# A change to a kernel

A Trainium2 kernel in Tile for eight cores. Each change is traced through the code before it is run; then its result is given, and at the end why.

## The inputs

From the reference program:

~~~python
kernel_name = 'mk_adj_preln_d4_adj_r2_318d94'
~~~

The reference program's inputs, by name, type and shape, before any split over the cores:

~~~text
x: bfloat16 [2048, 128]
adj: bfloat16 [2048, 2048]
L1_gnn_W: bfloat16 [128, 256]
L1_gnn_b: bfloat16 [128]
L2_gnn_conv_w: bfloat16 [7, 128, 128]
L2_gnn_conv_b: bfloat16 [7, 128]
L2_gnn_pool_w: bfloat16 [3, 128]
L2_gnn_bn_g: bfloat16 [7, 128]
L2_gnn_bn_b: bfloat16 [7, 128]
L3_gnn_weight: bfloat16 [256, 128]
~~~

## The kernel

This version passes the check below. Parts that the changes do not touch are left out, as marked.

~~~python
import numpy as np
import concourse.bass as bass
from concourse import mybir
P = 128
F = 128
NT = 16
R = 256
G = [list(range(8))]
BF = mybir.dt.bfloat16
HF = mybir.dt.float16
F32 = mybir.dt.float32
OP = mybir.AluOpType
AF = mybir.ActivationFunctionType
EPS = 1e-5
TINY = 1e-30
BIG = 1e30
def input_shard_spec():
    return {"x": (("core_a", "core_b", "hbm"), None)}
def kernel(tc, ins, outs):
    nc = tc.nc
    V, S, T, PL = nc.vector, nc.scalar, nc.tensor, nc.gpsimd
    adj, out = ins["adj"], outs[0]
    pid = nc.partition_id()
# ... lines 24 to 29 left out
    tri_np = (jl[:, :, None] < np.arange(R)[None, None, :]).astype(ml_dtypes.bfloat16)
    tri_d = nc.inline_tensor(np.ascontiguousarray(tri_np.transpose(1, 0, 2)).reshape(P, 2 * R), name="tri_tab")
    j5 = np.arange(512).reshape(4, P)
    tri5_np = (TINY * (j5[:, :, None] < np.arange(512)[None, None, :])).astype(ml_dtypes.bfloat16)
# ... lines 34 to 39 stand in the diff
    from contextlib import ExitStack
    with ExitStack() as es:
        pool = es.enter_context(tc.sbuf_pool(name="sb", bufs=1))
        pm = es.enter_context(tc.psum_pool(name="pm", bufs=4))
        pa = es.enter_context(tc.psum_pool(name="pa", bufs=2))
        pt = es.enter_context(tc.psum_pool(name="pt", bufs=2))
        big = es.enter_context(tc.sbuf_pool(name="big", bufs=1))
        cnt = [0]
        def at(shape, dt, nm, off):
            return big.tile(shape, dt, name=nm, offset=off * 1024)
        def shr(shape, dt, tag, bufs=2):
            return pool.tile(shape, dt, name=tag, tag=tag, bufs=bufs)
        def sb(shape, dt=F32, nm="t"):
            cnt[0] += 1
            return pool.tile(shape, dt, name=f"{nm}_{cnt[0]}")
        def ps(n=512):
            return pm.tile([P, 512], F32, name="mm", tag="mm")
        def ag(dst, src, pat="R p f -> S p R f"):
            with tc.collective(replica_groups=G, shared_outs=[dst], sems=1) as cc:
                (recv,) = cc.sems
                inc = cc.remote_dma_broadcast_einops(dst, src, remote_sem=recv, repeat=pat)
                cc.wait_inc(recv, inc, acquire=[dst])
        def a2a(dst, src, pat):
            with tc.collective(replica_groups=G, shared_outs=[dst], sems=1) as cc:
                (recv,) = cc.sems
                inc = cc.remote_dma_broadcast_einops(dst, src, remote_sem=recv, rearrange=pat)
                cc.wait_inc(recv, inc, acquire=[dst])
# ... lines 67 to 74 left out
        idf = sb([P, P], F32, "idf")
# ... lines 76 to 85 left out
        thr = sb([P, NT], F32, "thr")
        nc.sync.dma_start(out=thr[:], in_=thr_d[bass.ds(pid * P, P), :])
        cbc = sb([P, 1], F32, "cbc")
# ... lines 89 to 94 stand in the diff
        Rw = shr([P, 2, 2048], BF, "cmp", 1)
        man = es.enter_context(ExitStack())
        man.enter_context(tc.manual_schedule(engines={E.PE, E.DVE, E.Activation}))
# ... lines 98 to 101 left out
        onesb = sb([P, P], BF, "onesb")
# ... lines 103 to 107 left out
        io16 = sb([P, 1024], HF, "io16")
# ... lines 109 to 111 left out
        def warm(n, w=512):
            p = pt.tile([P, 512], F32, name="tp", tag="tp")
# ... lines 114 to 120 stand in the diff
                V.bn_stats(st[:, h, :], x[:, h, :])
# ... lines 122 to 138 stand in the diff
                    S.copy(d[:, h * P:(h + 1) * P], p[:, h * P:(h + 1) * P])
            return d
        def rowb(col, n, nm):
            rep = shr([P, n, P], F32, "rep2", 1) if n == 2 else at([P, n, P], F32, "rep4", 10)
            V.tensor_copy(rep[:], col.unsqueeze(2).to_broadcast([P, n, P]))
            p = ps()
            for h in range(n):
                T.matmul(p[:, h * P:(h + 1) * P], rep[:, h, :], idf[:], start=True, stop=True)
            d = sb([P, n * P], F32, nm) if n == 2 else at([P, n * P], F32, nm, {"dn2row": 12, "dn3row": 14}[nm])
            S.copy(d[:], p[:, 0:n * P])
            return d
        def diagcol(row, n, nm):
            d = sb([P, n], F32, nm)
            junk = shr([P, P], F32, "junk", 1)
            for h in range(n):
# ... lines 154 to 166 stand in the diff
            r = sb([P, n], F32, "rq")
            S.activation(r[:], src, AF.Sqrt)
            V.reciprocal(dst, r[:])
# ... lines 170 to 175 left out
        idb = sb([P, P], BF, "idb")
        V.tensor_copy(idb[:], idf[:])
        id2b = sb([P, P], BF, "id2b")
        V.tensor_scalar(id2b[:], idf[:], 2.0, None, op0=OP.mult)
        idh = sb([P, P], HF, "idh")
# ... lines 181 to 188 stand in the diff
        for a in range(2):
            T.transpose(tpw[:, a * P:(a + 1) * P], Wf[:, a * P:(a + 1) * P], idf[:])
        WT = sb([P, 2, F], F32, "WT")
        S.copy(WT[:].rearrange("p a f -> p (a f)"), tpw[:, 0:256])
        cs = pt.tile([P, 2], F32, name="tp", tag="tp")
# ... lines 194 to 199 left out
        V.tensor_tensor(inv[:], cs[:], z[:], op=OP.add)
        V.reciprocal(inv[:], inv[:])
# ... lines 202 to 208 stand in the diff
            for t in range(NT):
                mi = T.matmul(m0[:, h * F:(h + 1) * F], Ac[:, t, h * P:(h + 1) * P], h0g[:, t, :], start=t == 0, stop=t == NT - 1)
                if h == 0 and t == 0:
                    gate(nc.sync.dma_start(out=Rw[:], in_=adj[bass.ds(pid * R, R), :].rearrange("(h p) c -> p h c", p=P)), mi)
                    gate(nc.scalar.dma_start(out=cwb[:], in_=ins["L2_gnn_conv_w"][:, :, :].rearrange("k c o -> c k o")), mi)
# ... lines 214 to 220 stand in the diff
            T.matmul(g1p[:, h * F:(h + 1) * F], h1T[:, h * P:(h + 1) * P], WT[:, 1, :], start=True, stop=True)
        V.tensor_scalar(g1[:, 0, :], g1p[:, 0:F], rs1[:, 0:1], None, op0=OP.mult)
        S.activation(g1[:, 1, :], g1p[:, F:2 * F], AF.Copy, scale=rs1[:, 1:2])
        g1g = shr([P, NT, F], HF, "gath")
        ag(g1g[:].rearrange("p (r h) f -> p r (h f)", r=8), g1[:].rearrange("p h f -> p (h f)"))
        for k in range(4):
            tp = pt.tile([P, 4, R], BF, name="tp", tag="tp")
# ... lines 228 to 234 left out
        hxp = ps()
        for h in range(2):
            T.matmul(hxp[:, h * F:(h + 1) * F], h1T[:, h * P:(h + 1) * P], WT[:, 0, :], start=True, stop=True)
# ... lines 238 to 245 stand in the diff
        T.transpose(tpk[:, 0:24], pkf[:], idf[0:24, 0:24])
        cols = sb([P, 24], F32, "cols")
        V.tensor_copy(cols[:], tpk[:, 0:24])
# ... lines 249 to 253 left out
        rsqrt(rn[:], pn[:, 0:3], 3)
        ph = sb([P, 3], F32, "ph")
# ... lines 256 to 281 stand in the diff
                T.matmul(p[:, h * F:(h + 1) * F], xT[:, h * P:(h + 1) * P], w, start=True, stop=True)
            return p
        y0p = xw(h2T, cw[:, 0, :])
# ... lines 285 to 298 left out
        for h in range(2):
            blk = Ac[:, bass.ds(pid * 2 + h, 1), h * P:(h + 1) * P].rearrange("p a b -> p (a b)")
            V.scalar_tensor_tensor(djunk[:], blk, 2.0, idf[:], op0=OP.mult, op1=OP.mult, accum_out=dii[:, h:h + 1])
        warm(4)
        dpp = pt.tile([P, 2], F32, name="tp", tag="tp")
# ... lines 304 to 310 left out
        for h in range(2):
            for e in range(2):
                mi = T.matmul(z0[:, h * P:(h + 1) * P], y0[:, h, e, :], id2b[:], start=(h == 0 and e == 0), stop=False)
        for t in range(NT):
            for e in range(2):
                mi = T.matmul(z0[:, 0:R], y0g[:, t, e, :], AT[:, t, :], start=False, stop=(t == NT - 1 and e == 1))
# ... lines 317 to 324 left out
        def bnstat_ag(xT, n, nm):
            st = sb([P, 6], F32, nm)
            V.bn_stats(st[:], xT)
            sg = sb([P, 8, 6], F32, nm + "g")
            ag(sg[:], st[:])
            mv = sb([P, 2], F32, nm + "mv")
            bi = V.bn_aggr(mv[:], sg[:].rearrange("p r s -> p (r s)"))
            return mv, bi
        def affine(mean, var, k, nm, scale=1.0):
            sd = sb([P, 1], F32, nm + "sd")
            S.activation(sd[:], var, AF.Sqrt, bias=epsc[:, 0:1], scale=scale)
            a = sb([P, 1], F32, nm + "a")
            V.reciprocal(sd[:], sd[:])
            V.tensor_tensor(a[:], cols[:, 7 + k:8 + k], sd[:], op=OP.mult)
            c = sb([P, 1], F32, nm + "c")
            V.scalar_tensor_tensor(c[:], mean, a[:, 0:1], cols[:, 14 + k:15 + k], op0=OP.mult, op1=OP.subtract)
            return a, c
        mv0, bi0 = bnstat_ag(xr0[:], R, "bs0")
        a0, c0 = affine(mv0[:, 0:1], mv0[:, 1:2], 0, "af0")
        x0T = sb([P, R], F32, "x0T")
        V.tensor_scalar(x0T[:], xr0[:], a0[:], c0[:], op0=OP.mult, op1=OP.subtract)
        VT = [0, 1, 2, 3, 4, 5, 6, 7, 8, 9]
        PT_ = [10, 11]
# ... lines 348 to 382 stand in the diff
            for i, t in enumerate(ORD):
                acc(cmp[:, t, :], halfb if t in ST else onesb, last=i == NT - 1)
                if filler and i % 2 == 0:
# ... lines 386 to 417 stand in the diff
        P1b = sb([P, NT, P], HF, "P1b")
        Arow = sb([P, 2048], BF, "Arow")
# ... lines 420 to 439 stand in the diff
            ip = pt.tile([P, 2], F32, name="tp", tag="tp")
            for t in range(NT):
                V.tensor_scalar(P1b[:, t, :], io16[:, 0:P], rkb[:, t:t + 1], None, op0=OP.is_equal)
                T.matmul(ip[:, 0:1], P1b[:, t, :], nid[:, t:t + 1], start=t == 0, stop=t == NT - 1)
            idx = sb([P, 1], mybir.dt.int32, "idx")
            V.tensor_copy(idx[:], ip[:, 0:1])
# ... lines 446 to 457 stand in the diff
                    T.matmul(p[:], ArT[:, t, :], Wg[hf][:, t, :], start=t == 0, stop=t == NT - 1)
# ... lines 459 to 499 stand in the diff
            for h in range(2):
                for t in range(NT):
                    T.matmul(p[:, h:h + 1], lh[:, t, h * P:(h + 1) * P], rhs[:, t:t + 1], start=t == 0, stop=t == NT - 1)
# ... lines 503 to 505 left out
        V.tensor_copy(q1[:], qp[:])
        qall = sb([P, NT], F32, "qall")
# ... lines 508 to 514 stand in the diff
        dg1 = sb([P, 2], F32, "dg1")
        V.tensor_tensor(dg1[:], dgp[:], qe[:], op=OP.add)
        dn1 = sb([P, 2], F32, "dn1")
# ... lines 518 to 524 stand in the diff
            return yg
        def hop2(yg, nm):
            tp_ = ps()
# ... lines 528 to 536 left out
        def hop3(tt, tg, yd):
            zp = ps()
# ... lines 539 to 544 left out
        def ydiag(y, nm):
            yd = sb([P, 2, F], HF, nm)
            for h in range(2):
# ... lines 548 to 575 stand in the diff
        for t in range(NT):
            T.matmul(r2p[:, 0:1], P1b[:, t, :], rk2h[:, t:t + 1], start=t == 0, stop=t == NT - 1)
# ... lines 578 to 582 left out
        blk = Bc[:, bass.ds(pid * P, P)]
        V.tensor_tensor(blk, blk, offd[:], op=OP.mult)
        V.tensor_tensor(blk, blk, idf[:], op=OP.add)
        for k in range(2):
            tp = pt.tile([P, 4, P], HF, name="tp", tag="tp")
            for j in range(4):
                T.transpose(tp[:, j, :], Bc[:, (4 * k + j) * P:(4 * k + j + 1) * P], idh[:])
            if k:
# ... lines 591 to 596 stand in the diff
            V.tensor_scalar(P2c[:, c, :], io16[:, 0:512], r2all[:, c:c + 1], None, op0=OP.is_equal)
            T.matmul(w2sum[:], BcT[:, c, :], P2c[:, c, :], start=c == 0, stop=c == 7)
        W2o = sb([P, 512], HF, "W2o")
        S.copy(W2o[:, 0:256], w2sum[:, 0:256])
# ... lines 601 to 614 stand in the diff
        warm(4)
        dps = ps()
# ... lines 617 to 621 left out
        X = at([P, 8, 64], BF, "X", 56)
        a2a(X[:], D[:].rearrange("p (s f) -> p s f", s=8), "R p S f -> S p R f")
        w2sp = ps()
        def w2sel(q):
# ... lines 626 to 786 stand in the diff
        mv6, _ = bnstat_ag(u6[:], R, "bs6")
        a6, c6 = affine(mv6[:, 0:1], mv6[:, 1:2], 6, "af6")
# ... lines 789 to 817 stand in the diff
~~~

## The check

Each version is built for the chip and then run in the instruction-level simulator with its race detector on. The run must end, and the outputs must be finite and agree with the reference within bounds. A version can fail by a data race, a semaphore race, a deadlock, NaN or inf, wrong values, a read of memory that it has not written, or a refusal by the build. The simulator fills memory that was never written with NaN and refuses most reads of bytes that still belong to an earlier tile. Tile gives a tile its slot at its first write; tiles of one tag take their slots in the order in which the code first writes them, while other ready work may be reordered; a deadlock over slots is found when the kernel is built.

## Change 1, to the kernel above

~~~diff
--- before.py
+++ after.py
@@ -34,6 +34,11 @@
     tri5_d = nc.inline_tensor(np.ascontiguousarray(tri5_np.transpose(1, 0, 2)).reshape(P, 4 * 512), name="tri5_tab")
     cb_np = np.repeat(np.arange(8, dtype=np.float32) * P, P).reshape(8 * P, 1)
     cb_d = nc.inline_tensor(cb_np, name="cb_tab")
+    om_np = np.ones((8, P, 4, 64), np.float32)
+    for c in range(8):
+        for f in range(64):
+            om_np[c, (64 * c + f) % P, (64 * c + f) // P, f] = 0.0
+    om_d = nc.inline_tensor(om_np.reshape(8 * P, 256).astype(ml_dtypes.bfloat16), name="om_tab")
     nid_np = (np.arange(NT)[None, :] * P + np.arange(P)[:, None]).astype(np.float16)
     nid_d = nc.inline_tensor(nid_np, name="nid_tab")
     id_d = nc.inline_tensor(np.eye(P, dtype=np.float32), name="id_tab")
@@ -89,6 +94,8 @@
         nc.sync.dma_start(out=cbc[:], in_=cb_d[bass.ds(pid * P, P), :])
         nid = sb([P, NT], HF, "nid")
         nc.sync.dma_start(out=nid[:], in_=nid_d[:, :])
+        offm = sb([P, 256], BF, "offm")
+        nc.sync.dma_start(out=offm[:], in_=om_d[bass.ds(pid * P, P), :])
         cwb = sb([P, 7, F], BF, "cwb")
         w3b = sb([P, 2, F], BF, "w3b")
         tri = sb([P, 2, R], BF, "tri")
@@ -114,7 +121,7 @@
             for _ in range(n):
                 T.matmul(p[:, 0:w], wjunk[:, 0:P], wjunk[:, 0:w], start=True, stop=True)
         warm(10)
-        def ln(x, nm):
+        def ln(x, nm, dt=F32):
             st = sb([P, 2, 6], F32, nm + "st")
             mv = sb([P, 2, 2], F32, nm + "mv")
             for h in range(2):
@@ -122,17 +129,17 @@
                 V.bn_aggr(mv[:, h, :], st[:, h, :])
             sd = sb([P, 2], F32, nm + "sd")
             S.activation(sd[:], mv[:, :, 1], AF.Sqrt, bias=epsc[:, 0:1], scale=1.0)
-            c = shr([P, 2, F], F32, "lnn", 2)
+            c = shr([P, 2, F], F32, "lnn", 2) if dt == F32 else sb([P, 2, F], dt, nm + "c")
             for h in range(2):
                 V.tensor_scalar(c[:, h, :], x[:, h, :], mv[:, h, 0:1], 0.0, op0=OP.subtract, op1=OP.max)
             rs = sb([P, 2], F32, nm + "rs")
             V.reciprocal(rs[:], sd[:])
             return c, rs
-        def trans_f32(src, nm, n=2):
-            p = ps()
-            d = sb([P, n * P], F32, nm)
-            for h in range(n):
-                T.transpose(p[:, h * P:(h + 1) * P], src[:, h, :], idf[:])
+        def trans(src, nm, dt=F32):
+            p = ps() if dt == F32 else pt.tile([P, 2 * P], dt, name="tp", tag="tp")
+            d = sb([P, 2 * P], dt, nm)
+            for h in range(2):
+                T.transpose(p[:, h * P:(h + 1) * P], src[:, h, :], idf[:] if dt == F32 else idh[:])
                 if h % 2:
                     V.tensor_copy(d[:, h * P:(h + 1) * P], p[:, h * P:(h + 1) * P])
                 else:
@@ -154,13 +161,13 @@
                 V.scalar_tensor_tensor(junk[:], row[:, h * P:(h + 1) * P], 1.0, idf[:], op0=OP.mult, op1=OP.mult,
                                        accum_out=d[:, h:h + 1])
             return d
-        def dnorm(dst, src, n):
+        def dnorm(dst, src, n, add=0.0):
             m = sb([P, n], F32, "dm")
-            V.tensor_scalar(m[:], src, TINY, None, op0=OP.max)
+            V.tensor_scalar(m[:], src, add, TINY, op0=OP.add, op1=OP.max)
             r = sb([P, n], F32, "dr")
             S.activation(r[:], m[:], AF.Sqrt)
             g = sb([P, n], F32, "dg")
-            V.tensor_scalar(g[:], src, 0.0, None, op0=OP.is_gt)
+            V.tensor_scalar(g[:], src, add, 0.0, op0=OP.add, op1=OP.is_gt)
             V.reciprocal(r[:], r[:])
             V.tensor_tensor(dst, g[:], r[:], op=OP.mult)
         def rsqrt(dst, src, n):
@@ -181,8 +188,6 @@
         V.tensor_copy(idh[:], idf[:])
         offd = sb([P, P], F32, "offd")
         V.tensor_scalar(offd[:], idf[:], -1.0, 1.0, op0=OP.mult, op1=OP.add)
-        bth = sb([P, NT], F32, "bth")
-        V.tensor_scalar(bth[:], thr[:], 0.0, 0.5, op0=OP.is_gt, op1=OP.subtract)
         Wf = sb([P, 256], F32, "Wf")
         V.tensor_copy(Wf[:], Wb[:])
         tpw = ps()
@@ -202,7 +207,7 @@
         nz = sb([P, 2], F32, "nz")
         V.tensor_scalar(nz[:], z[:], -1.0, 1.0, op0=OP.mult, op1=OP.add)
         V.tensor_tensor(inv[:], inv[:], nz[:], op=OP.mult)
-        warm(6)
+        warm(3)
         x1 = sb([P, 2, F], F32, "x1")
         m0 = ps()
         for h in range(2):
@@ -214,7 +219,7 @@
             V.scalar_tensor_tensor(x1[:, h, :], m0[:, h * F:(h + 1) * F], inv[:, h:h + 1], xb[:, h, :], op0=OP.mult, op1=OP.add)
         AT = sb([P, NT, R], BF, "AT")
         c1_, rs1 = ln(x1, "l1")
-        h1T = trans_f32(c1_, "h1T")
+        h1T = trans(c1_, "h1T")
         g1p = ps()
         g1 = sb([P, 2, F], HF, "g1")
         for h in range(2):
@@ -238,8 +243,22 @@
         hx = sb([P, 2, F], F32, "hx")
         for h in range(2):
             V.scalar_tensor_tensor(hx[:, h, :], hxp[:, h * F:(h + 1) * F], rs1[:, h:h + 1], bL1[:], op0=OP.mult, op1=OP.add)
+        rjunk = at([P, 2048], BF, "rjunk", 40)
+        dg0 = sb([P, 2], F32, "dg0")
+        V.tensor_scalar(rjunk[:], Rw[:, 1, :], 1.0, None, op0=OP.mult, op1=OP.add, accum_out=dg0[:, 1:2])
+        S.activation(rjunk[:], Rw[:, 0, :], AF.Copy, accum_out=dg0[:, 0:1])
+        m1 = ps()
+        t1 = sb([P, 2, F], F32, "t1")
+        x2 = sb([P, 2, F], F32, "x2")
+        for h in range(2):
+            for t in range(NT):
+                T.matmul(m1[:, h * F:(h + 1) * F], AT[:, t, h * P:(h + 1) * P], g1g[:, t, :], start=t == 0, stop=t == NT - 1)
+            V.tensor_tensor(t1[:, h, :], m1[:, h * F:(h + 1) * F], hx[:, h, :], op=OP.add)
+            V.scalar_tensor_tensor(x2[:, h, :], t1[:, h, :], 0.0, x1[:, h, :], op0=OP.max, op1=OP.add)
         cw = sb([P, 7, F], F32, "cw")
         S.copy(cw[:], cwb[:])
+        cwh = sb([P, 7, F], HF, "cwh")
+        PL.tensor_copy(cwh[:], cwb[:])
         pkf = sb([24, F], F32, "pkf")
         V.tensor_copy(pkf[:], pk[:])
         tpk = ps()
@@ -256,26 +275,15 @@
         V.tensor_tensor(ph[:], cols[:, 21:24], rn[:], op=OP.mult)
         prep = sb([P, 3, P], F32, "prep")
         V.tensor_copy(prep[:], ph[:].unsqueeze(2).to_broadcast([P, 3, P]))
-        m1 = ps()
-        t1 = sb([P, 2, F], F32, "t1")
-        x2 = sb([P, 2, F], F32, "x2")
-        for h in range(2):
-            for t in range(NT):
-                T.matmul(m1[:, h * F:(h + 1) * F], AT[:, t, h * P:(h + 1) * P], g1g[:, t, :], start=t == 0, stop=t == NT - 1)
-            V.tensor_tensor(t1[:, h, :], m1[:, h * F:(h + 1) * F], hx[:, h, :], op=OP.add)
-            V.scalar_tensor_tensor(x2[:, h, :], t1[:, h, :], 0.0, x1[:, h, :], op0=OP.max, op1=OP.add)
-        rjunk = at([P, 2048], BF, "rjunk", 40)
-        dg0 = sb([P, 2], F32, "dg0")
-        for h in range(2):
-            S.activation(rjunk[:], Rw[:, h, :], AF.Copy, accum_out=dg0[:, h:h + 1])
-        warm(8)
+        bth = sb([P, NT], F32, "bth")
+        V.tensor_scalar(bth[:], thr[:], 0.0, 0.5, op0=OP.is_gt, op1=OP.subtract)
+        warm(4)
         c2_, rs2 = ln(x2, "l2")
-        V.tensor_scalar(dg0[:], dg0[:], 2.0, None, op0=OP.add)
         dn0 = sb([P, 2], F32, "dn0")
-        dnorm(dn0[:], dg0[:], 2)
+        dnorm(dn0[:], dg0[:], 2, 2.0)
         rd2 = sb([P, 2], F32, "rd2")
         V.tensor_tensor(rd2[:], rs2[:], dn0[:], op=OP.mult)
-        h2T = trans_f32(c2_, "h2T")
+        h2T = trans(c2_, "h2T")
         def xw(xT, w, n=2):
             p = ps()
             for h in range(n):
@@ -348,35 +356,27 @@
         ST = [12, 13, 14, 15]
         ORD = [0, 1, 12, 2, 10, 3, 13, 4, 5, 14, 6, 7, 11, 15, 8, 9]
         OFFS = 64.0 * len(ST)
-        def rank_dist(srow, scol, nm, filler=None, loads=None, mid=None):
+        def rank_dist(srow, scol, nm, filler=None, pre=None):
             sall = sb([P, NT], F32, nm + "sall")
             ag(sall[:].rearrange("p (r h) -> p r h", r=8), scol[:])
             tie = shr([P, 2, R], BF, "tie", 1)
             for h in range(2):
                 V.scalar_tensor_tensor(tie[:, h, :], srow[:], scol[:, h:h + 1], tri[:, h, :], op0=OP.is_equal, op1=OP.mult)
-            if mid:
-                mid()
-            rp = ps()
+            if pre:
+                pre()
             rc = ps()
-            first = [True]
-            def acc(x, lh, last=False):
-                T.matmul(rp[:, 0:R], lh[:], x, start=first[0], stop=last)
+            def acc(x, lh, first=False, last=False):
                 for h in range(2):
-                    T.matmul(rc[:, h:h + 1], x[:, h * P:(h + 1) * P], lh[:, 0:1], start=first[0] and h == 0, stop=last and h == 1)
-                first[0] = False
-            for h in range(2):
-                acc(tie[:, h, :], onesb)
-            if filler:
-                filler(3)
+                    T.matmul(rc[:, h:h + 1], x[:, h * P:(h + 1) * P], lh[:, 0:1], start=first and h == 0, stop=last and h == 1)
+            for h in range(2):
+                acc(tie[:, h, :], onesb, first=h == 0)
             cmp = shr([P, NT, R], BF, "cmp", 1)
             sg = shr([P, 2, R], F32, "sgn", 1)
             for t in PT_:
                 PL.tensor_scalar(cmp[:, t, :], srow[:], sall[:, t:t + 1], thr[:, t:t + 1], op0=OP.subtract, op1=OP.is_lt)
-            for t in ORD:
+            for i, t in enumerate(ORD):
                 if t in VT:
-                    ci = V.tensor_scalar(cmp[:, t, :], srow[:], sall[:, t:t + 1], thr[:, t:t + 1], op0=OP.subtract, op1=OP.is_lt)
-                    if t == 0 and loads:
-                        loads(ci)
+                    V.tensor_scalar(cmp[:, t, :], srow[:], sall[:, t:t + 1], thr[:, t:t + 1], op0=OP.subtract, op1=OP.is_lt)
                 elif t in ST:
                     S.activation(sg[:, t % 2, :], srow[:], AF.Sign, bias=sall[:, t:t + 1], scale=-1.0)
                     S.activation(cmp[:, t, :], sg[:, t % 2, :], AF.Sign, bias=bth[:, t:t + 1], scale=1.0)
@@ -386,32 +386,26 @@
                     filler(1)
             rcol = sb([P, 2], F32, nm + "rcol")
             V.tensor_scalar(rcol[:], rc[:, 0:2], OFFS, None, op0=OP.add)
-            return rp, rcol
+            return rcol
         sp0 = ps()
         T.matmul(sp0[:, 0:R], prep[:, 0, :], x0T[:], start=True, stop=True)
         srow0 = sb([P, R], F32, "srow0")
         S.copy(srow0[:], sp0[:, 0:R])
         scol0 = diagcol(srow0, 2, "scol0")
         y1p = xw(x0T, cw[:, 1, :])
-        rp1, rcol1 = rank_dist(srow0, scol0, "rk1")
+        rcol1 = rank_dist(srow0, scol0, "rk1")
         rk1 = sb([P, NT], F32, "rk1all")
         ag(rk1[:].rearrange("p (r h) -> p r h", r=8), rcol1[:])
         val1 = sb([P, 2], F32, "val1")
         S.activation(val1[:], scol0[:], AF.Tanh)
         S.activation(tinyc[:], epsc[:], AF.Sqrt)
-        mrow = sb([P, R], F32, "mrow")
-        V.tensor_scalar(mrow[:], rp1[:, 0:R], 1024.0 - OFFS, None, op0=OP.is_lt)
         mcol = sb([P, 2], F32, "mcol")
         V.tensor_scalar(mcol[:], rcol1[:], 1024.0, None, op0=OP.is_lt)
-        vm1 = sb([P, 2], F32, "vm1")
-        V.tensor_tensor(vm1[:], val1[:], mcol[:], op=OP.mult)
-        y1v = sb([P, 2, F], F32, "y1v")
-        for h in range(2):
-            V.tensor_scalar(y1v[:, h, :], y1p[:, h * F:(h + 1) * F], vm1[:, h:h + 1], None, op0=OP.mult)
-        negrow = sb([P, R], F32, "negrow")
-        V.tensor_scalar(negrow[:], mrow[:], BIG, -BIG, op0=OP.mult, op1=OP.add)
+        P1o = sb([P, 2, 1024], HF, "P1o")
+        for h in range(2):
+            V.tensor_scalar(P1o[:, h, :], io16[:], rcol1[:, h:h + 1], None, op0=OP.is_equal)
         mall = sb([P, NT], HF, "mall")
-        mi = V.tensor_scalar(mall[:], rk1[:], 1024.0, None, op0=OP.is_lt)
+        V.tensor_scalar(mall[:], rk1[:], 1024.0, None, op0=OP.is_lt)
         P1 = at([P, NT, 1024], HF, "P1", 0)
         Wg = [at([P, NT, 512], HF, "Wg%d" % k, 32 + 16 * k) for k in range(2)]
         Wo = [sb([P, 2, 512], HF, "Wo%d" % k) for k in range(2)]
@@ -420,20 +414,24 @@
         ArT = sb([P, NT, P], BF, "ArT")
         Bc = sb([P, 1024], HF, "Bc")
         BcT = sb([P, 8, P], HF, "BcT")
+        def pgen():
+            for hf in range(2):
+                for t in range(NT):
+                    V.tensor_scalar(P1[:, t, hf * 512:hf * 512 + 512], io16[:, hf * 512:hf * 512 + 512], rk1[:, t:t + 1],
+                                    None, op0=OP.is_equal)
+                    yield
         def wgen():
             for hf in range(2):
-                pp = [pa.tile([P, 512], F32, name="a2", tag="a2") for _ in range(2)]
                 cs_ = slice(hf * 512, hf * 512 + 512)
-                for t in range(NT):
-                    V.tensor_scalar(P1[:, t, cs_], io16[:, cs_], rk1[:, t:t + 1], None, op0=OP.is_equal)
-                    for h in range(2):
-                        T.matmul(pp[h][:], AT[:, t, h * P:(h + 1) * P], P1[:, t, cs_], start=t == 0, stop=t == NT - 1)
+                for h in range(2):
+                    pp = pa.tile([P, 512], F32, name="a2", tag="a2")
+                    T.matmul(pp[:], id2b[:], P1o[:, h, cs_], start=True, stop=False)
+                    for t in range(NT):
+                        T.matmul(pp[:], AT[:, t, h * P:(h + 1) * P], P1[:, t, cs_], start=False, stop=t == NT - 1)
+                        if t % 2:
+                            yield
+                    S.copy(Wo[hf][:, h, :], pp[:])
                     yield
-                P1o = shr([P, 2, 512], HF, "P1o", 1)
-                for h in range(2):
-                    V.tensor_scalar(P1o[:, h, :], io16[:, cs_], rcol1[:, h:h + 1], None, op0=OP.is_equal)
-                    V.scalar_tensor_tensor(Wo[hf][:, h, :], P1o[:, h, :], 2.0, pp[h][:], op0=OP.mult, op1=OP.add)
-                yield
         def ggen():
             rkb = sb([P, NT], F32, "rkb")
             V.tensor_scalar(rkb[:], rk1[:], cbc[:, 0:1], None, op0=OP.subtract)
@@ -446,12 +444,6 @@
             PL.indirect_dma_start(out=Arow[:], out_offset=None, in_=adj[:, :],
                                   in_offset=bass.IndirectOffsetOnAxis(ap=idx[:, 0:1], axis=0))
         def bgen():
-            for k in range(2):
-                tp = pt.tile([P, 8, P], BF, name="tp", tag="tp")
-                for j in range(8):
-                    T.transpose(tp[:, j, :], Arow[:, (8 * k + j) * P:(8 * k + j + 1) * P], idb[:])
-                S.copy(ArT[:, 8 * k:8 * k + 8, :], tp[:])
-                yield
             for hf in range(2):
                 p = pa.tile([P, 512], F32, name="a2", tag="a2")
                 for t in range(NT):
@@ -459,41 +451,47 @@
                     if t % 2:
                         yield
                 S.copy(Bc[:, hf * 512:hf * 512 + 512], p[:])
-        wg, bg = wgen(), bgen()
+                yield
+        def atrans():
+            for k in range(2):
+                tp = pt.tile([P, 8, P], BF, name="tp", tag="tp")
+                for j in range(8):
+                    T.transpose(tp[:, j, :], Arow[:, (8 * k + j) * P:(8 * k + j + 1) * P], idb[:])
+                if k:
+                    V.tensor_copy(ArT[:, 8 * k:8 * k + 8, :], tp[:])
+                else:
+                    S.copy(ArT[:, 8 * k:8 * k + 8, :], tp[:])
+        pg, wg, bg = pgen(), wgen(), bgen()
         def fill(g, n):
             for _ in range(n):
                 if next(g, 1) == 1:
                     return
-        def ag_w(hf):
-            ag(Wg[hf][:].rearrange("p (r h) f -> p r (h f)", r=8), Wo[hf][:].rearrange("p h f -> p (h f)"))
-        def masked_bn(zp, dnrow, msk, k, cntn, nm, n=R, dist=True, mid=None):
+        def ag_w(hf, h):
+            ag(Wg[hf][:].rearrange("p (r h) f -> p h r f", r=8)[:, h], Wo[hf][:, h, :])
+        def masked_bn(zp, dnrow, msk2, k, nm, n=R, dist=True, mid=None):
             u = shr([P, n], F32, "u256", 1) if n == R else at([P, n], F32, "u512", 16)
             V.tensor_tensor(u[:], zp, dnrow, op=OP.mult)
             xr = shr([P, n], F32, "xr256", 1) if n == R else at([P, n], F32, "xr512", 18)
-            S.activation(xr[:], u[:], AF.Relu, bias=cols[:, k:k + 1], scale=1.0)
+            V.tensor_scalar(xr[:], u[:], cols[:, k:k + 1], 0.0, op0=OP.add, op1=OP.max)
             xm = shr([P, n], F32, "xm256", 1) if n == R else at([P, n], F32, "xm512", 20)
-            st = sb([P, 2], F32, nm + "st")
-            V.scalar_tensor_tensor(xm[:], xr[:], 1.0, msk, op0=OP.mult, op1=OP.mult, accum_out=st[:, 0:1])
-            S.activation(u[:], xm[:], AF.Square, accum_out=st[:, 1:2])
+            V.tensor_tensor(xm[:], xr[:], msk2, op=OP.mult)
+            st = sb([P, 6], F32, nm + "st")
+            V.bn_stats(st[:], xm[:])
+            mv = sb([P, 2], F32, nm + "mv")
             if dist:
-                sg = sb([P, 8, 2], F32, nm + "sg")
+                sg = sb([P, 8, 6], F32, nm + "sg")
                 ag(sg[:], st[:])
                 if mid:
                     mid()
-                sm = sb([P, 2], F32, nm + "sm")
-                V.tensor_reduce(out=sm[:], in_=sg[:].rearrange("p r s -> p s r"), axis=mybir.AxisListType.X, op=OP.add)
+                V.bn_aggr(mv[:], sg[:].rearrange("p r s -> p (r s)"))
             else:
-                sm = st
-            mq = sb([P, 2], F32, nm + "mq")
-            V.tensor_scalar(mq[:], sm[:], 1.0 / cntn, None, op0=OP.mult)
-            m2 = sb([P, 1], F32, nm + "m2")
-            V.tensor_tensor(m2[:], mq[:, 0:1], mq[:, 0:1], op=OP.mult)
-            var = sb([P, 1], F32, nm + "var")
-            V.tensor_tensor(var[:], mq[:, 1:2], m2[:], op=OP.subtract)
-            V.tensor_scalar(var[:], var[:], 0.0, None, op0=OP.max)
-            a, c = affine(mq[:, 0:1], var[:], k, nm)
+                V.bn_aggr(mv[:], st[:])
+            nv = sb([P, 1], F32, nm + "nv")
+            V.scalar_tensor_tensor(nv[:], mv[:, 0:1], mv[:, 0:1], mv[:, 1:2], op0=OP.mult, op1=OP.subtract)
+            V.tensor_scalar(nv[:], nv[:], 0.0, None, op0=OP.min)
+            a, c = affine(mv[:, 0:1], nv[:], k, nm, scale=-0.5)
             xT = sb([P, n], F32, nm + "xT") if n == R else at([P, n], F32, nm + "xT", 22)
-            V.tensor_scalar(xT[:], xm[:], a[:], c[:], op0=OP.mult, op1=OP.subtract)
+            V.tensor_scalar(xT[:], xr[:], a[:], c[:], op0=OP.mult, op1=OP.subtract)
             return xT
         def colsum(lh, rhs):
             p = pt.tile([P, 2], F32, name="tp", tag="tp")
@@ -508,7 +506,10 @@
         ag(qall[:].rearrange("p (r h) -> p r h", r=8), q1[:])
         qe = sb([P, 2], F32, "qe")
         V.scalar_tensor_tensor(qe[:], q1[:], 2.0, e2[:], op0=OP.mult, op1=OP.add)
-        fill(wg, 4)
+        vm1 = sb([P, 2], F32, "vm1")
+        V.tensor_tensor(vm1[:], val1[:], mcol[:], op=OP.mult)
+        fill(pg, 5)
+        fill(wg, 2)
         qh = sb([P, NT], HF, "qh")
         V.tensor_copy(qh[:], qall[:])
         dgp = colsum(AT, qh)
@@ -518,7 +519,7 @@
         dnorm(dn1[:], dg1[:], 2)
         y1 = sb([P, 2, F], HF, "y1")
         for h in range(2):
-            V.tensor_scalar(y1[:, h, :], y1v[:, h, :], dn1[:, h:h + 1], None, op0=OP.mult)
+            V.tensor_scalar(y1[:, h, :], y1p[:, h * F:(h + 1) * F], vm1[:, h:h + 1], dn1[:, h:h + 1], op0=OP.mult, op1=OP.mult)
         def hop1(y, nm):
             yg = shr([P, NT, F], HF, "gath")
             ag(yg[:].rearrange("p (r h) f -> p r (h f)", r=8), y[:].rearrange("p h f -> p (h f)"))
@@ -548,28 +549,52 @@
                 V.tensor_scalar(yd[:, h, :], y[:, h, :], e2[:, h:h + 1], None, op0=OP.mult)
             return yd
         y1g = hop1(y1, "y1")
+        fill(pg, 11)
+        fill(wg, 7)
+        dn1row = rowb(dn1[:], 2, "dn1row")
+        mrow = rowb(mcol[:], 2, "mrow")
         yd1 = ydiag(y1, "yd1")
-        dn1row = rowb(dn1[:], 2, "dn1row")
         dm1 = sb([P, 2], F32, "dm1")
         V.tensor_tensor(dm1[:], dn1[:], mcol[:], op=OP.mult)
-        fill(wg, 6)
+        fill(wg, 2)
+        fill(pg, 5)
         tt1, t1g = hop2(y1g, "y1")
+        ag_w(0, 0)
         fill(wg, 7)
-        ag_w(0)
+        ggen()
+        ag_w(0, 1)
+        fill(pg, 11)
+        negrow = sb([P, R], F32, "negrow")
+        V.tensor_scalar(negrow[:], mrow[:], BIG, -BIG, op0=OP.mult, op1=OP.add)
+        mrow2 = sb([P, R], F32, "mrow2")
+        V.tensor_scalar(mrow2[:], mrow[:], 2.0, None, op0=OP.mult)
         z1 = hop3(tt1, t1g, yd1)
-        x1T = masked_bn(z1[:, 0:R], dn1row[:], mrow[:], 1, 1024.0, "b1", mid=lambda: (fill(wg, 7), ggen()))
+        fill(wg, 9)
+        def mid1():
+            ag_w(1, 0)
+            fill(wg, 8)
+        x1T = masked_bn(z1[:, 0:R], dn1row[:], mrow2[:], 1, "b1", mid=mid1)
         sp1 = ps()
         T.matmul(sp1[:, 0:R], prep[:, 1, :], x1T[:], start=True, stop=True)
+        fill(wg, 1)
         srow1 = sb([P, R], F32, "srow1")
         V.tensor_tensor(srow1[:], sp1[:, 0:R], mrow[:], op=OP.mult)
         V.tensor_tensor(srow1[:], srow1[:], negrow[:], op=OP.add)
         scol1 = diagcol(srow1, 2, "scol1")
         val2 = sb([P, 2], F32, "val2")
-        rp2, rcol2 = rank_dist(srow1, scol1, "rk2", filler=lambda n: fill(bg, n), mid=lambda: (fill(wg, 1000), ag_w(1)))
+        def pre2():
+            ag_w(1, 1)
+            atrans()
+        rcol2 = rank_dist(srow1, scol1, "rk2", filler=lambda n: fill(bg, n), pre=pre2)
+        rk2 = sb([P, NT], F32, "rk2all")
+        ag(rk2[:].rearrange("p (r h) -> p r h", r=8), rcol2[:])
+        fill(bg, 1)
         S.activation(val2[:], scol1[:], AF.Tanh)
         S.activation(tinyc[:], epsc[:], AF.Sqrt)
-        rk2 = sb([P, NT], F32, "rk2all")
-        ag(rk2[:].rearrange("p (r h) -> p r h", r=8), rcol2[:])
+        w2p = xw(x1T, cw[:, 2, :])
+        x1h = sb([P, R], HF, "x1h")
+        PL.tensor_copy(x1h[:], x1T[:])
+        fill(bg, 4)
         rk2h = sb([P, NT], HF, "rk2h")
         V.tensor_copy(rk2h[:], rk2[:])
         r2p = pt.tile([P, 2], F32, name="tp", tag="tp")
@@ -591,6 +616,15 @@
                 V.tensor_copy(BcT[:, 4 * k:4 * k + 4, :], tp[:])
             else:
                 S.copy(BcT[:, 4 * k:4 * k + 4, :], tp[:])
+        ondm = sb([P, 256], BF, "ondm")
+        V.tensor_scalar(ondm[:], offm[:], -1.0, 1.0, op0=OP.mult, op1=OP.add)
+        vm2 = sb([P, 2], F32, "vm2")
+        V.tensor_tensor(vm2[:], val2[:], mcol[:], op=OP.mult)
+        w2 = sb([P, 2, F], HF, "w2")
+        for h in range(2):
+            S.activation(w2[:, h, :], w2p[:, h * F:(h + 1) * F], AF.Copy, scale=vm2[:, h:h + 1])
+        w2g = at([P, NT, F], HF, "w2g", 32)
+        ag(w2g[:].rearrange("p (r h) f -> p r (h f)", r=8), w2[:].rearrange("p h f -> p (h f)"))
         P2c = at([P, 8, 512], HF, "P2c", 16)
         w2sum = ps()
         for c in range(8):
@@ -601,14 +635,6 @@
         V.tensor_copy(W2o[:, 256:512], w2sum[:, 256:512])
         W2g = at([P, 8, 512], HF, "W2g", 24)
         ag(W2g[:], W2o[:])
-        vm2 = sb([P, 2], F32, "vm2")
-        V.tensor_tensor(vm2[:], val2[:], mcol[:], op=OP.mult)
-        w2p = xw(x1T, cw[:, 2, :])
-        w2 = sb([P, 2, F], HF, "w2")
-        for h in range(2):
-            V.tensor_scalar(w2[:, h, :], w2p[:, h * F:(h + 1) * F], vm2[:, h:h + 1], None, op0=OP.mult)
-        w2g = at([P, NT, F], HF, "w2g", 32)
-        ag(w2g[:].rearrange("p (r h) f -> p r (h f)", r=8), w2[:].rearrange("p h f -> p (h f)"))
         P2 = at([P, NT, 512], HF, "P2", 0)
         for t in range(NT):
             V.tensor_scalar(P2[:, t, :], io16[:, 0:512], rk2[:, t:t + 1], None, op0=OP.is_equal)
@@ -626,161 +652,176 @@
             for t in range(NT):
                 T.matmul(w2sp[:, q * F:(q + 1) * F], P2[:, t, q * P:(q + 1) * P], w2g[:, t, :], start=t == 0, stop=t == NT - 1)
         w2sel(0)
-        w2sel(1)
         C2o = sb([P, 4, 64], BF, "C2o")
         c2p = ps()
         for q in range(4):
             for c in range(8):
                 T.matmul(c2p[:, q * 64:(q + 1) * 64], P2c[:, c, q * P:(q + 1) * P], X[:, c, :], start=c == 0, stop=c == 7)
-        V.tensor_copy(C2o[:].rearrange("p q f -> p (q f)"), c2p[:, 0:256])
+        C2of = C2o[:].rearrange("p q f -> p (q f)")
+        V.tensor_tensor(C2of, c2p[:, 0:256], offm[:], op=OP.mult)
+        V.tensor_tensor(C2of, C2of, ondm[:], op=OP.add)
         C2r = at([P, 8, 4, 64], BF, "C2r", 36)
         ag(C2r[:].rearrange("p r q f -> p r (q f)"), C2o[:].rearrange("p q f -> p (q f)"))
+        w2sel(1)
         w2sel(2)
         w2sel(3)
-        man.close()
         tri5 = at([P, 4, 512], BF, "tri5", 57)
         nc.sync.dma_start(out=tri5[:].rearrange("p h r -> p (h r)"), in_=tri5_d[:, :])
-        w3 = sb([P, 2, F], F32, "w3")
+        w3 = sb([P, 2, F], HF, "w3")
         PL.tensor_copy(w3[:], w3b[:])
-        w2s = at([P, 4, F], F32, "w2s", 4)
-        S.copy(w2s[:].rearrange("p q f -> p (q f)"), w2sp[:])
+        P2o = at([P, 2, 512], BF, "P2o", 32)
+        for h in range(2):
+            V.tensor_scalar(P2o[:, h, :], io16[:, 0:512], rcol2[:, h:h + 1], None, op0=OP.is_equal)
         B2 = at([P, 4, 512], BF, "B2", 40)
-        V.tensor_copy(B2[:].rearrange("p q (r f) -> p r q f", r=8), C2r[:])
-        def fixdiag(M):
-            for q in range(4):
-                blk = M[:, q, q * P:(q + 1) * P]
-                V.tensor_tensor(blk, blk, offd[:], op=OP.mult)
-                V.tensor_tensor(blk, blk, idf[:], op=OP.add)
-        fixdiag(B2)
+        dg2 = sb([P, 4], F32, "dg2")
+        for q in range(4):
+            dst = B2[:, q, :].rearrange("p (r f) -> p r f", r=8)
+            if q % 2:
+                S.activation(dst, C2r[:, :, q, :], AF.Copy, accum_out=dg2[:, q:q + 1])
+            else:
+                V.tensor_scalar(dst, C2r[:, :, q, :], 1.0, None, op0=OP.mult, op1=OP.add, accum_out=dg2[:, q:q + 1])
+        dn2 = sb([P, 4], F32, "dn2")
+        dnorm(dn2[:], dg2[:], 4, 1.0)
         B2T = at([P, 4, 512], BF, "B2T", 44)
         for q in range(4):
             tp = pt.tile([P, 512], BF, name="tp", tag="tp")
             for r in range(4):
                 T.transpose(tp[:, r * P:(r + 1) * P], B2[:, r, q * P:(q + 1) * P], idb[:])
-            S.copy(B2T[:, q, :], tp[:])
-        dg2 = sb([P, 4], F32, "dg2")
-        V.tensor_reduce(out=dg2[:], in_=B2[:], axis=mybir.AxisListType.X, op=OP.add)
-        V.tensor_scalar(dg2[:], dg2[:], 1.0, None, op0=OP.add)
-        dn2 = sb([P, 4], F32, "dn2")
-        dnorm(dn2[:], dg2[:], 4)
-        dn2row = rowb(dn2[:], 4, "dn2row")
+            if q % 2:
+                S.copy(B2T[:, q, :], tp[:])
+            else:
+                V.tensor_copy(B2T[:, q, :], tp[:])
         def scale4(psrc, col, nm):
             y = at([P, 4, F], HF, nm, {"y2": 28, "y3": 29, "y4": 30}[nm])
             for q in range(4):
-                V.tensor_scalar(y[:, q, :], psrc[:, q * F:(q + 1) * F], col[:, q:q + 1], None, op0=OP.mult)
+                if q % 2:
+                    S.activation(y[:, q, :], psrc[:, q * F:(q + 1) * F], AF.Copy, scale=col[:, q:q + 1])
+                else:
+                    V.tensor_scalar(y[:, q, :], psrc[:, q * F:(q + 1) * F], col[:, q:q + 1], None, op0=OP.mult)
             return y
         def apply4(y, M):
             zp = ps()
             for q in range(4):
-                T.matmul(zp[:, q * P:(q + 1) * P], y[:, q, :], idb[:], start=q == 0, stop=False)
+                T.matmul(zp[:, q * P:(q + 1) * P], y[:, q, :], idh[:], start=q == 0, stop=False)
             for q in range(4):
                 T.matmul(zp[:], y[:, q, :], M[:, q, :], start=False, stop=q == 3)
             return zp
-        def bn512(zp, dnrow, k, nm):
+        def bn512(zp, dnrow, k, nm, dt):
             u = at([P, 512], F32, "u512", 16)
             V.tensor_tensor(u[:], zp[:], dnrow[:], op=OP.mult)
             xr = at([P, 512], F32, "xr512", 18)
-            S.activation(xr[:], u[:], AF.Relu, bias=cols[:, k:k + 1], scale=1.0)
+            V.tensor_scalar(xr[:], u[:], cols[:, k:k + 1], 0.0, op0=OP.add, op1=OP.max)
             st = sb([P, 6], F32, nm + "st")
             V.bn_stats(st[:], xr[:])
             mv = sb([P, 2], F32, nm + "mv")
             V.bn_aggr(mv[:], st[:])
             a, c = affine(mv[:, 0:1], mv[:, 1:2], k, nm)
-            xT = at([P, 512], F32, nm + "xT", {"b2": 24, "b4": 26}[nm])
+            xT = at([P, 512], dt, nm + "xT", {"b2": 24, "b4": 26}[nm])
             V.tensor_scalar(xT[:], xr[:], a[:], c[:], op0=OP.mult, op1=OP.subtract)
             return xT
-        y2 = scale4(w2s[:].rearrange("p q f -> p (q f)"), dn2, "y2")
+        y2 = scale4(w2sp, dn2, "y2")
         z2 = apply4(y2, B2T)
-        x2T = bn512(z2, dn2row, 2, "b2")
+        dn2row = rowb(dn2[:], 4, "dn2row")
         B3T = at([P, 4, 512], BF, "B3T", 48)
         for q in range(4):
             p = pa.tile([P, 512], F32, name="a2", tag="a2")
             for k in range(4):
                 T.matmul(p[:], B2[:, k, q * P:(q + 1) * P], B2T[:, k, :], start=k == 0, stop=k == 3)
             S.copy(B3T[:, q, :], p[:])
-        fixdiag(B3T)
+        x2T = bn512(z2, dn2row, 2, "b2", F32)
         sp2 = ps()
         T.matmul(sp2[:], prep[:, 2, :], x2T[:], start=True, stop=True)
         srow2 = at([P, 512], F32, "srow2", 6)
         S.copy(srow2[:], sp2[:])
+        x2h = at([P, 512], HF, "x2h", 2)
+        V.tensor_copy(x2h[:], x2T[:])
+        w3p = xw(x2h, cwh[:, 3, :], 4)
         scol2 = diagcol(srow2, 4, "scol2")
         val3 = sb([P, 4], F32, "val3")
         S.activation(val3[:], scol2[:], AF.Tanh)
         S.activation(tinyc[:], epsc[:], AF.Sqrt)
-        w3p = xw(x2T, cw[:, 3, :], 4)
-        w3v = at([P, 4, F], F32, "w3v", 2)
-        for q in range(4):
-            V.tensor_scalar(w3v[:, q, :], w3p[:, q * F:(q + 1) * F], val3[:, q:q + 1], None, op0=OP.mult)
         rp3 = ps()
+        rc3 = pt.tile([P, 4], F32, name="tp", tag="tp")
         cmp3 = at([P, 4, 512], BF, "cmp3", 52)
-        for q in range(4):
-            V.scalar_tensor_tensor(cmp3[:, q, :], srow2[:], scol2[:, q:q + 1], tri5[:, q, :], op0=OP.subtract, op1=OP.is_lt)
-            T.matmul(rp3[:], onesb[:], cmp3[:, q, :], start=q == 0, stop=q == 3)
-        m3row = at([P, 512], F32, "m3row", 8)
-        V.tensor_scalar(m3row[:], rp3[:], 256.0, None, op0=OP.is_lt)
-        m3col = diagcol(m3row, 4, "m3col")
+        for q in (3, 0, 1, 2):
+            eng = PL if q == 3 else V
+            eng.scalar_tensor_tensor(cmp3[:, q, :], srow2[:], scol2[:, q:q + 1], tri5[:, q, :], op0=OP.subtract, op1=OP.is_lt)
+        for q in range(4):
+            for r in range(4):
+                T.matmul(rc3[:, r:r + 1], cmp3[:, q, r * P:(r + 1) * P], onesb[:, 0:1], start=q == 0 and r == 0, stop=q == 3 and r == 3)
         m3h = sb([P, 4], BF, "m3h")
-        V.tensor_copy(m3h[:], m3col[:])
+        V.tensor_scalar(m3h[:], rc3[:], 256.0, None, op0=OP.is_lt)
         dg3p = pt.tile([P, 4], F32, name="tp", tag="tp")
+        for q in range(4):
+            V.tensor_tensor(B3T[:, q, q * P:(q + 1) * P], B3T[:, q, q * P:(q + 1) * P], offd[:], op=OP.mult)
+            V.tensor_tensor(B3T[:, q, q * P:(q + 1) * P], B3T[:, q, q * P:(q + 1) * P], idf[:], op=OP.add)
         for q in range(4):
             for k in range(4):
                 T.matmul(dg3p[:, q:q + 1], B3T[:, k, q * P:(q + 1) * P], m3h[:, k:k + 1], start=k == 0, stop=k == 3)
-        dg3 = sb([P, 4], F32, "dg3")
-        V.tensor_scalar(dg3[:], dg3p[:], 1.0, None, op0=OP.add)
+        for q in range(4):
+            T.matmul(rp3[:], onesb[:], cmp3[:, q, :], start=q == 0, stop=q == 3)
+        mv3 = sb([P, 4], F32, "mv3")
+        V.tensor_tensor(mv3[:], val3[:], m3h[:], op=OP.mult)
         dn3 = sb([P, 4], F32, "dn3")
-        dnorm(dn3[:], dg3[:], 4)
+        dnorm(dn3[:], dg3p[:], 4, 1.0)
         dm3 = sb([P, 4], F32, "dm3")
-        V.tensor_tensor(dm3[:], dn3[:], m3col[:], op=OP.mult)
+        V.tensor_tensor(dm3[:], dn3[:], mv3[:], op=OP.mult)
+        y3 = scale4(w3p, dm3, "y3")
+        z3 = apply4(y3, B3T)
         dn3row = rowb(dn3[:], 4, "dn3row")
-        y3 = scale4(w3v[:].rearrange("p q f -> p (q f)"), dm3, "y3")
-        z3 = apply4(y3, B3T)
-        x3T = masked_bn(z3[:], dn3row[:], m3row[:], 3, 256.0, "b3", n=512, dist=False)
-        x4i = at([P, 512], F32, "x4i", 0)
-        V.tensor_tensor(x4i[:], x3T[:], m3row[:], op=OP.mult)
-        V.tensor_tensor(x4i[:], x4i[:], x2T[:], op=OP.add)
-        y4p = xw(x4i, cw[:, 4, :], 4)
+        m3row2 = at([P, 512], F32, "m3row2", 8)
+        V.tensor_scalar(m3row2[:], rp3[:], 256.0, 2.0, op0=OP.is_lt, op1=OP.mult)
+        P2T = at([P, 4, R], HF, "P2T", 34)
+        for q in range(4):
+            tp = pt.tile([P, R], BF, name="tp", tag="tp")
+            for h in range(2):
+                T.transpose(tp[:, h * P:(h + 1) * P], P2o[:, h, q * P:(q + 1) * P], idb[:])
+            S.copy(P2T[:, q, :], tp[:])
+        warm(6)
+        x3T = masked_bn(z3[:], dn3row[:], m3row2[:], 3, "b3", n=512, dist=False)
+        x4h = at([P, 512], HF, "x4h", 0)
+        V.scalar_tensor_tensor(x3T[:], x3T[:], 0.5, m3row2[:], op0=OP.mult, op1=OP.mult)
+        V.tensor_tensor(x4h[:], x3T[:], x2T[:], op=OP.add)
+        y4p = xw(x4h, cwh[:, 4, :], 4)
         y4 = scale4(y4p, dn2, "y4")
         z4 = apply4(y4, B2T)
-        x4T = bn512(z4, dn2row, 4, "b4")
-        P2o = at([P, 2, 512], BF, "P2o", 32)
-        for h in range(2):
-            V.tensor_scalar(P2o[:, h, :], io16[:, 0:512], rcol2[:, h:h + 1], None, op0=OP.is_equal)
-        P2T = at([P, 4, R], HF, "P2T", 34)
-        for q in range(4):
-            tp = pt.tile([P, R], BF, name="tp", tag="tp")
-            for h in range(2):
-                T.transpose(tp[:, h * P:(h + 1) * P], P2o[:, h, q * P:(q + 1) * P], idb[:])
-            V.tensor_copy(P2T[:, q, :], tp[:])
-        v5p = xw(x4T, cw[:, 5, :], 4)
+        warm(7)
+        x4T = bn512(z4, dn2row, 4, "b4", HF)
+        v5p = xw(x4T, cwh[:, 5, :], 4)
         v5 = sb([P, 4, F], HF, "v5")
-        S.copy(v5[:].rearrange("p q f -> p (q f)"), v5p[:])
+        S.copy(v5[:, 0:2, :].rearrange("p q f -> p (q f)"), v5p[:, 0:256])
+        V.tensor_copy(v5[:, 2:4, :].rearrange("p q f -> p (q f)"), v5p[:, 256:512])
         y5p = ps()
-        for h in range(2):
-            T.matmul(y5p[:, h * F:(h + 1) * F], x1T[:, h * P:(h + 1) * P], cw[:, 5, :], start=True, stop=False)
+        y5 = sb([P, 2, F], HF, "y5")
+        for h in range(2):
+            T.matmul(y5p[:, h * F:(h + 1) * F], x1h[:, h * P:(h + 1) * P], cwh[:, 5, :], start=True, stop=False)
             for q in range(4):
                 T.matmul(y5p[:, h * F:(h + 1) * F], P2T[:, q, h * P:(h + 1) * P], v5[:, q, :], start=False, stop=q == 3)
-        y5 = sb([P, 2, F], HF, "y5")
-        for h in range(2):
-            V.tensor_scalar(y5[:, h, :], y5p[:, h * F:(h + 1) * F], dm1[:, h:h + 1], None, op0=OP.mult)
+        V.tensor_scalar(y5[:, 0, :], y5p[:, 0:F], dm1[:, 0:1], None, op0=OP.mult)
+        S.activation(y5[:, 1, :], y5p[:, F:2 * F], AF.Copy, scale=dm1[:, 1:2])
         y5g = hop1(y5, "y5")
         yd5 = ydiag(y5, "yd5")
+        warm(6)
         tt5, t5g = hop2(y5g, "y5")
+        warm(6)
         z5 = hop3(tt5, t5g, yd5)
-        x5T = masked_bn(z5[:, 0:R], dn1row[:], mrow[:], 5, 1024.0, "b5")
-        x6i = sb([P, R], F32, "x6i")
-        V.tensor_tensor(x6i[:], x5T[:], mrow[:], op=OP.mult)
-        V.tensor_tensor(x6i[:], x6i[:], x0T[:], op=OP.add)
-        y6p = xw(x6i, cw[:, 6, :])
+        warm(8)
+        x5T = masked_bn(z5[:, 0:R], dn1row[:], mrow2[:], 5, "b5")
+        x6h = sb([P, R], HF, "x6h")
+        V.scalar_tensor_tensor(x5T[:], x5T[:], 0.5, mrow2[:], op0=OP.mult, op1=OP.mult)
+        V.tensor_tensor(x6h[:], x5T[:], x0T[:], op=OP.add)
+        y6p = xw(x6h, cwh[:, 6, :])
         y6 = sb([P, 2, F], HF, "y6")
-        for h in range(2):
-            V.tensor_scalar(y6[:, h, :], y6p[:, h * F:(h + 1) * F], dn0[:, h:h + 1], None, op0=OP.mult)
-        y6g = shr([P, NT, F], HF, "gath")
-        ag(y6g[:].rearrange("p (r h) f -> p r (h f)", r=8), y6[:].rearrange("p h f -> p (h f)"))
+        V.tensor_scalar(y6[:, 0, :], y6p[:, 0:F], dn0[:, 0:1], None, op0=OP.mult)
+        S.activation(y6[:, 1, :], y6p[:, F:2 * F], AF.Copy, scale=dn0[:, 1:2])
+        y6g = hop1(y6, "y6")
+        warm(7)
         z6 = ps()
         for h in range(2):
             T.matmul(z6[:, h * P:(h + 1) * P], y6[:, h, :], id2b[:], start=h == 0, stop=False)
         for t in range(NT):
             T.matmul(z6[:, 0:R], y6g[:, t, :], AT[:, t, :], start=False, stop=t == NT - 1)
+        warm(8)
         u6 = sb([P, R], F32, "u6")
         V.tensor_tensor(u6[:], z6[:, 0:R], dn0row[:], op=OP.mult)
         V.tensor_scalar(u6[:], u6[:], cols[:, 6:7], None, op0=OP.add)
@@ -789,29 +830,30 @@
         x7T = sb([P, R], F32, "x7T")
         V.tensor_scalar(x7T[:], u6[:], a6[:], c6[:], op0=OP.mult, op1=OP.subtract)
         x7p = ps()
+        x3 = sb([P, 2, F], F32, "x3")
         for h in range(2):
             T.transpose(x7p[:, h * P:(h + 1) * P], x7T[:, h * P:(h + 1) * P], idf[:])
-        x3 = sb([P, 2, F], F32, "x3")
-        V.tensor_tensor(x3[:].rearrange("p h f -> p (h f)"), x7p[:, 0:256], x2[:].rearrange("p h f -> p (h f)"), op=OP.add)
-        c3_, rs3 = ln(x3, "l3")
-        h3T = trans_f32(c3_, "h3T")
+            V.tensor_tensor(x3[:, h, :], x7p[:, h * P:(h + 1) * P], x2[:, h, :], op=OP.add)
+        c3_, rs3 = ln(x3, "l3", HF)
+        warm(4)
+        h3T = trans(c3_, "h3T", HF)
         g3p = xw(h3T, w3[:, 1, :])
         g3 = sb([P, 2, F], HF, "g3")
         V.tensor_scalar(g3[:, 0, :], g3p[:, 0:F], rs3[:, 0:1], None, op0=OP.mult)
         S.activation(g3[:, 1, :], g3p[:, F:2 * F], AF.Copy, scale=rs3[:, 1:2])
-        g3g = shr([P, NT, F], HF, "gath")
-        ag(g3g[:].rearrange("p (r h) f -> p r (h f)", r=8), g3[:].rearrange("p h f -> p (h f)"))
+        g3g = hop1(g3, "g3")
         r3p = xw(h3T, w3[:, 0, :])
-        r3 = sb([P, 2 * F], F32, "r3")
-        for h in range(2):
-            V.scalar_tensor_tensor(r3[:, h * F:(h + 1) * F], r3p[:, h * F:(h + 1) * F], rs3[:, h:h + 1], x3[:, h, :],
-                                   op0=OP.mult, op1=OP.add)
+        r3 = sb([P, 2, F], F32, "r3")
+        for h in range(2):
+            V.scalar_tensor_tensor(r3[:, h, :], r3p[:, h * F:(h + 1) * F], rs3[:, h:h + 1], x3[:, h, :], op0=OP.mult, op1=OP.add)
+        warm(7)
         m3 = ps()
+        o = sb([P, 2, F], BF, "o")
+        og = at([P, 2, 8, F], BF, "og", 60)
         for h in range(2):
             for t in range(NT):
                 T.matmul(m3[:, h * F:(h + 1) * F], AT[:, t, h * P:(h + 1) * P], g3g[:, t, :], start=t == 0, stop=t == NT - 1)
-        o = sb([P, 2 * F], BF, "o")
-        V.tensor_tensor(o[:], m3[:, 0:256], r3[:], op=OP.add)
-        og = at([P, NT, F], BF, "og", 60)
-        ag(og[:].rearrange("p (r h) f -> p r (h f)", r=8), o[:])
-        nc.sync.dma_start(out=out[:, :].rearrange("(t p) f -> p t f", p=P), in_=og[:])
+            V.tensor_tensor(o[:, h, :], m3[:, h * F:(h + 1) * F], r3[:, h, :], op=OP.add)
+            ag(og[:, h], o[:, h, :])
+            nc.sync.dma_start(out=out[:, :].rearrange("(r h p) f -> p h r f", p=P, h=2)[:, h], in_=og[:, h])
+        man.close()
~~~

### Trace

1. Hunks in diff order.
- `om_d` table and `offm` load (SBUF, 512 B per partition).
- `ln` and `trans` gain a dtype. `trans` at HF uses tag `tp` and `idh`.
- `dnorm` gains `add`. `bth` moves later and warm counts change.
- `rjunk`/`dg0` and `m1`/`x2` move up. `cwh` is new, written by `PL`.
- `rank_dist` loses `rp`, one `mm` tile. `mid` becomes `pre`.
- `P1o` becomes one 4 KiB tile. `pgen` is split from `wgen`, `atrans` from `bgen`. `ag_w` sends one half each.
- `masked_bn` uses `bn_stats` over a mask doubled to 2.
- `mrow` comes from `rowb`. The `w2g` gather moves up.
- The diagonal fix moves onto `C2o`. `w2sp` is read straight from PSUM.
- `cmp3` slice 3 goes to `PL`. `rc3` replaces `m3col`.
- The tail uses HF operands and sends the output in two halves. `man.close()` moves to the end.

2. Does `om_np` hit the diagonal? Core c holds columns 64c..64c+63, and C2 row q*128+p. The zero is at p=(64c+f)%128, q=(64c+f)//128. For c=0, f=0 it is p=0, q=0; for c=3, f=5, 197 gives p=69, q=1; for c=7, f=63, 511 gives p=127, q=3. The DMA row `pid * P` selects core c. `C2of` is multiplied by `offm`, and `ondm` (one minus it) is added. Only one input is in PSUM. The diagonal becomes 1, as `fixdiag` made it.

3. Is `P1` written before `wgen` reads it? `pgen` needs 32 nexts: 5+11+5+11 = 32. `wgen` takes 9 nexts per (hf, h), 36 in all.
- pg 5 writes t 0–4; wg 2 reads t 0–3.
- pg totals 16; wg 7 reaches 9, which reads to t=15 and copies `Wo[0][:, 0]`.
- wg 2 gives 11; pg 5 writes hf 1, t 0–4.
- `ag_w(0, 0)` reads half 0, copied at next 9. wg 7 gives 18, copying half 1 before `ag_w(0, 1)`.
- pg 11 completes 32; wg 9 gives 27, copying `Wo[1][:, 0]` before `mid1` sends it.
- wg 8 gives 35; `fill(wg, 1)` gives 36, before `pre2` calls `ag_w(1, 1)`.
Every read follows its write in code order.

4. Are the halves placed correctly? `"p (r h) f -> p h r f"` then `[:, h]` gives [128, 8, 512], block t=2r+h. The source is [128, 512], matching `"R p f -> S p R f"`. The two gathers address disjoint blocks.

5. Is `bgen` completed? It needs 18 nexts to reach the second copy into `Bc`. The printed calls give 8 from the filler (i = 0, 2, ..., 14), then 1 and 4: 13. Five are missing in print. The old generator needed 19 nexts and printed calls gave 3+8 = 11, so at least 8 came from lines left out before `blk = Bc[...]`. Those lines are unchanged and supply at least the 5 needed.

6. Does program order on three engines close a cycle over `mm` (4 slots)? `sp0`, `y1p`, `rc`: `y1` reads `y1p` before the `dn1row` and `mrow` tiles. Later the order is `w2sp`, `c2p`, `z2`, `dn2row`, `sp2`. `y2` reads `w2sp` before `z2` is written, and `bn512` reads `z2` before `sp2`. Then `w3p`, `rp3`, `z3`, `dn3row`, and the fifth is `y4p`. It takes `w3p`'s slot, read by `y3` long before. `rp3` is read by `m3row2` and `z3` by `masked_bn` before their slots return. No old tile's reader follows the new tile's first write.

7. Tag `tp` (2 slots): `rc3` is read by `m3h` before `dg3p` is needed; `dg3p` is read by `dnorm` before the `P2T` transposes. Tag `a2`: `wgen` now has one tile live at a time, and `B3T` copies each tile out.

8. Do accumulation flags hold? `rc` starts only at the first column; `rc3` starts only at q=0, r=0. The Trainium skill's PSUM page says `first_mm` clears the whole bank, and that a clear bit makes the next write overwrite. So r=1, 2, 3 overwrite first and then add. `dg3p` starts per column, but each column's four matmuls finish before the next start. `wgen` begins with `id2b` at `start=True`, then adds sixteen: 2*P1o plus A*P1, as before.

9. Is the masked variance right? With half the entries kept, xm=2x on kept ones: mean(xm)=mu and mean(xm²)=2q. Thus var_m=2q-mu², and (var_m-mu²)/2 = q-mu². `nv` is mu²-var_m, clamped at most 0, with `scale=-0.5`. The counts are 1024 of 2048 and 256 of 512, so both halves hold. `xT` now comes from unmasked `xr`; does that leak? `srow1` is multiplied by `mrow`, `w2` by `vm2`, `y5` by `dm1`, and x3T and x5T by 0.5 times the doubled mask. All are masked.

10. Offsets in `big`, in KiB. `w2g` 32–36 over `Wg[0]`: its last readers, `bgen`'s matmuls, come earlier. `P2o` 32–34 and `P2T` 34–36 follow `w2sel(3)`, the last read of `w2g`. `x2h` 2–3, `srow2` 6–8, `m3row2` 8–10, `rep4` 10–12 and `dn2row` 12–14 follow the last read of `P2` 0–16. `x4T` 26–27 is clear of `x2T` 24–26, which `x4h` reads. `og` 60–64 meets `tri5` 57–61, whose last read is `cmp3`.

11. Operand dtypes: `x2h`, `x4h`, `x4T`, `x6h`, `x1h` and `h3T` are HF and meet `cwh` or `w3`, both HF. `h1T`, `h2T`, `x0T` and `x1T` are F32 and meet F32 weights. `trans` at HF has HF source, `idh` and output. Every HF name is written before use, `x1h` and `cwh` by `PL` from SBUF.

12. `PL.scalar_tensor_tensor` has only SBUF operands, so the rule against PSUM on GpSimd is met. The Trainium skill does not say whether that form is accepted there. `tensor_scalar` with `op1=OP.add`, no second scalar and `accum_out` rests on builder semantics not printed; its accumulators `dg0` and `dg2` are F32. These remain the open build risks.

13. Removed names: neither call passes `loads`; no printed line needs `mrow` from `rp1`; `mi` on `mall` has no printed reader. `dg0` no longer holds the added 2, and `dnorm(..., 2, 2.0)` supplies it; lines left out after it might read it, which cannot be settled. `dg2` and `dg3p` likewise get `add` 1.0.

14. Tail: the `m3` and `x7p` halves share a bank between PE and DVE. Tile serializes same-bank pairs, and PE waits only on earlier DVE reads, so no cycle forms. `og[:, h]` and the output view `p h r f` at h are both [128, 8, 128], and row (2r+h)*128+p matches. SBUF growth is about 4 KiB net, and the total cannot be formed.

15. Forecast: no fault follows from the printed lines. The riskiest new access is `wgen`'s read of `P1` written by `pgen`, closed by `fill(pg, 5)` and `fill(pg, 11)` ahead of each fill of `wg`. What remains is builder acceptance from step 12 and space. A pass is expected.

Verdict before the run: it passes the check (chance of passing: 80 in 100).

### Result

The version was refused by the build.

~~~text
ValueError: I-1595: Engine Pool is invalid for TensorScalarPtr instruction. Must be DVE. A scalar_tensor_tensor runs only on the Vector engine (DVE), and the compiler refuses the program. Use nc.vector.scalar_tensor_tensor
~~~

## Trying a fix

Step 12 left open whether the call is accepted; the build refuses it. The message's Pool is `PL`, which `eng = PL if q == 3 else V` selects for `cmp3` slice 3. Every `scalar_tensor_tensor` must run on DVE, so all four slices need `V`; no other printed call uses `PL` for it.

~~~diff
--- before.py
+++ after.py
@@ -745,6 +745,5 @@
         cmp3 = at([P, 4, 512], BF, "cmp3", 52)
         for q in (3, 0, 1, 2):
-            eng = PL if q == 3 else V
-            eng.scalar_tensor_tensor(cmp3[:, q, :], srow2[:], scol2[:, q:q + 1], tri5[:, q, :], op0=OP.subtract, op1=OP.is_lt)
+            V.scalar_tensor_tensor(cmp3[:, q, :], srow2[:], scol2[:, q:q + 1], tri5[:, q, :], op0=OP.subtract, op1=OP.is_lt)
         for q in range(4):
             for r in range(4):
~~~

All four `cmp3` slices now use the form that the earlier version built on `V`, with the same operands. No tile or byte is added, and all four writes precede the `rc3` matmuls in code order, so no wait cycle is added. The first refusal may hide another: the `accum_out` forms, space, a slot deadlock over the tail now under the manual schedule, or the float16 error bounds. A pass is still the likelier outcome. Chance of passing: 72 in 100.

The patched version passed the check.

The run confirms that the patched version builds and passes the check; it was not run on a chip. The patch cures the fault for the check. It takes back the move of slice 3 to `PL`, while the order `(3, 0, 1, 2)` stays. The rest of the change passed only together with this edit.

## Why change 1 failed

The deciding rule comes from the build's message: a `scalar_tensor_tensor` is built for the Vector engine alone, whatever memory its operands lie in. The PSUM page's bar on GpSimd is a separate rule, and these four SBUF operands already met it. Before the change the `cmp3` loop called `V` for every slice, so the rule was never tested there.

On a chip. The build refuses this version, so no program exists and nothing reaches a chip.

The trace in hindsight. Step 12 stopped short. It reached the line and left the call's acceptance as an open risk. Only the operands' memory had been checked, yet step 15 forecast a pass, and that forecast was the false step. The printed code held a warning, though no proof: every printed `scalar_tensor_tensor` before the change is a `V` call, while `PL` carries `tensor_scalar`, `tensor_copy` and an indirect DMA. A reader who knew the builder's engine rule could have decided it. Step 15 then named the `P1` read as riskiest, although step 12's call was the less supported.

Step 9 mentions only the product at `srow1`; there `negrow` is added as well, so dropped columns become -BIG. Its finding stands. Step 10 gives `rep4` one place, though it is written for `dn2row` and again for `dn3row`; its claim holds for both.

To carry over. When a change moves an instruction to another engine, check that the engine accepts that instruction form, not only that its operands lie in memory the engine can reach. `tensor_scalar` on Pool in the passing code does not license `scalar_tensor_tensor` there.
